# A change to a kernel

A Trainium2 kernel in Tile for eight cores. Each change is traced through the code before it is run; then its result is given, and at the end why.

## The inputs

From the reference program:

~~~python
kernel_name = 'mk_vit_tower_cls_d1_tok_img1024_r4_600986'
~~~

The reference program's inputs, by name, type and shape, before any split over the cores:

~~~text
x: bfloat16 [16, 512, 256, 4]
cls_tok: bfloat16 [1, 1, 256]
L0_tok_W0: bfloat16 [512, 256]
L0_tok_W1: bfloat16 [512, 256]
L0_tok_Wo: bfloat16 [256, 512]
L0_attn_w_q: bfloat16 [256, 256]
L0_attn_w_k: bfloat16 [256, 256]
L0_attn_w_v: bfloat16 [256, 256]
L0_attn_w_o: bfloat16 [256, 256]
L0_ffn_gate_w: bfloat16 [256, 8]
L0_ffn_gate_up_w: bfloat16 [8, 256, 1024]
L0_ffn_down_w: bfloat16 [8, 512, 256]
~~~

## The kernel

This version passes the check below.

~~~python
from contextlib import ExitStack
import concourse.bass as bass
import concourse.tile as tile
from concourse import mybir
from concourse.masks import make_identity
F32 = mybir.dt.float32
BF = mybir.dt.bfloat16
H16 = mybir.dt.float16
I32 = mybir.dt.int32
I16 = mybir.dt.int16
U32 = mybir.dt.uint32
ALU = mybir.AluOpType
ACTF = mybir.ActivationFunctionType
AX = mybir.AxisListType
NB = 15
PW = 130
NROW = 1026
RNDF = 12582912.0
RND16 = 1536.0
SAFE = 40.0
def input_shard_spec():
    return {"x": (("core_a", "core_b", "hbm"), None, None, None)}
def kernel(tc: tile.TileContext, ins: dict, outs: list) -> None:
    nc = tc.nc
    out = outs[0]
    x = ins["x"]
    V, S, G, T = nc.vector, nc.scalar, nc.gpsimd, nc.tensor
    st = ExitStack()
    with st:
        cp = st.enter_context(tc.sbuf_pool(name="const", bufs=1))
        bp = st.enter_context(tc.sbuf_pool(name="batch", bufs=2))
        wp = st.enter_context(tc.sbuf_pool(name="work", bufs=2))
        pss = st.enter_context(tc.psum_pool(name="pss", bufs=2))
        pso = st.enter_context(tc.psum_pool(name="pso", bufs=1))
        psa = st.enter_context(tc.psum_pool(name="psa", bufs=1))
        psm = st.enter_context(tc.psum_pool(name="psm", bufs=2))
        ist = ExitStack()
        ip = ist.enter_context(tc.sbuf_pool(name="init", bufs=1))
        def pm(shape, dt=F32):
            return psm.tile(shape, dt, name="pm")
        def pa(shape, dt=F32):
            return psa.tile(shape, dt, name="pa")
        def po_(shape, dt=F32):
            return pso.tile(shape, dt, name="po")
        def ps(shape, dt=F32):
            return pss.tile(shape, dt, name="sc")
        xbig = [ip.tile([128, 4, 256, 4], BF, name=f"xbig{b}") for b in range(2)]
        wraw = {}
        wall = ip.tile([128, 4, 2, 256], BF, name="wall")
        gw = cp.tile([128, 2, 8], BF, name="gw")
        clsr = cp.tile([2, 256], BF, name="clsr")
        def load(dst, src):
            nc.sync.dma_start(out=dst, in_=src)
        def load_x(h):
            load(xbig[0][:, 2 * h:2 * h + 2], x[0, h * 256:h * 256 + 256].rearrange("(t p) d e -> p t d e", p=128))
        def load_w(nm):
            wraw[nm] = ip.tile([128, 4, 256], BF, name=nm)
            load(wraw[nm][:], ins["L0_tok_" + nm][:, :].rearrange("(t p) d -> p t d", p=128))
        load_w("W0")
        load_x(0)
        load_w("W1")
        load_x(1)
        for i, nm in enumerate(("q", "k", "v")):
            load(wall[:, i], ins["L0_attn_w_" + nm][:, :].rearrange("(t p) d -> p t d", p=128))
        wraw["Wo"] = ip.tile([128, 2, 512], BF, name="Wo")
        load(wraw["Wo"][:], ins["L0_tok_Wo"][:, :].rearrange("(t p) e -> p t e", p=128))
        for k in range(2):
            load(clsr[k:k + 1], ins["cls_tok"][0])
        load(wall[:, 3], ins["L0_attn_w_o"][:, :].rearrange("(t p) d -> p t d", p=128))
        load(gw[:], ins["L0_ffn_gate_w"][:, :].rearrange("(t p) e -> p t e", p=128))
        load(xbig[1][:], x[1].rearrange("(t p) d e -> p t d e", p=128))
        gup = cp.tile([128, 8, 2, 1024], BF, name="gup")
        dwn = cp.tile([128, 8, 4, 256], BF, name="dwn")
        for e in range(0, 8, 2):
            load(gup[:, e:e + 2], ins["L0_ffn_gate_up_w"][e:e + 2].rearrange("e (t p) h -> p e t h", p=128))
            load(dwn[:, e:e + 2], ins["L0_ffn_down_w"][e:e + 2].rearrange("e (t p) d -> p e t d", p=128))
        idb = cp.tile([128, 128], BF, name="idb")
        make_identity(nc, idb[:])
        warm = cp.tile([1, 1], F32, name="warm")
        V.memset(warm[:], 0.0)
        S.activation(warm[:], warm[:], ACTF.Exp)
        idh = cp.tile([128, 128], H16, name="idh")
        V.tensor_copy(idh[:], idb[:])
        ones = cp.tile([128, 128], F32, name="ones")
        V.memset(ones[:], 1.0)
        onesq = cp.tile([128, 128], BF, name="onesq")
        V.memset(onesq[:], 1.0)
        mrnd = cp.tile([128, 1], F32, name="mrnd")
        V.memset(mrnd[:], -RND16)
        mhalf = cp.tile([128, 5], F32, name="mhalf")
        V.memset(mhalf[:], -0.5)
        hm4 = cp.tile([128, 4], F32, name="hm4")
        G.memset(hm4[:], 1.0)
        G.affine_select(out=hm4[:], in_=hm4[:], compare_op=ALU.is_ge, fill=0.0, base=0, pattern=[[-32, 4]], channel_multiplier=1)
        G.affine_select(out=hm4[:], in_=hm4[:], compare_op=ALU.is_ge, fill=0.0, base=31, pattern=[[32, 4]], channel_multiplier=-1)
        hsel = cp.tile([128, 4, 16], BF, name="hsel")
        G.memset(hsel[:], 0.0)
        for g in range(4):
            G.tensor_copy(hsel[:, g, 4 * g:4 * g + 4], hm4[:])
        mask16 = cp.tile([16, 16, 32], BF, name="mask16")
        G.memset(mask16[:], 1.0)
        G.affine_select(out=mask16[:], in_=mask16[:], compare_op=ALU.is_equal, fill=0.0, base=0, pattern=[[1, 16], [0, 32]],
                        channel_multiplier=-1)
        sel16 = cp.tile([16, 16, 32], BF, name="sel16")
        G.affine_select(out=sel16[:], in_=mask16[:], compare_op=ALU.is_equal, fill=0.0, base=-16, pattern=[[0, 16], [1, 32]],
                        channel_multiplier=0)
        wz = cp.tile([128, 512], BF, name="wz")
        V.memset(wz[:], 0.0)
        pw = pm([128, 512])
        for i in range(8):
            T.matmul(pw[:], wz[:, 0:128], wz[:], start=True, stop=True)
        Kmt = cp.tile([128, 2, 4, 512], BF, name="Km")
        V.memset(Kmt[:], 0.0)
        Km = [Kmt[:, 0], Kmt[:, 1]]
        def transpose_weight(src, nt, nk, name, eng, pm):
            dst = cp.tile([128, nk, nt * 128], BF, name=name)
            p = pm([128, nk, nt, 128], BF)
            for t_ in range(nt):
                for k in range(nk):
                    T.transpose(p[:, k, t_], src[:, t_, k * 128:(k + 1) * 128], idb[:])
            eng(dst[:].rearrange("p k e -> p (k e)"), p[:].rearrange("p k t e -> p (k t e)"))
            return dst
        W0T = transpose_weight(wraw["W0"], 4, 2, "W0T", V.tensor_copy, pa)
        W1T = transpose_weight(wraw["W1"], 4, 2, "W1T", V.tensor_copy, po_)
        def aff(eng, out_, in_, scale, bias=None):
            if eng is S:
                S.activation(out_, in_, ACTF.Identity, scale=scale, bias=0.0 if bias is None else bias)
            elif bias is None:
                eng.tensor_scalar(out_, in_, scale, None, ALU.mult)
            else:
                eng.tensor_scalar(out_, in_, scale, bias, ALU.mult, ALU.add)
        def copy(eng, out_, in_):
            (S.copy if eng is S else eng.tensor_copy)(out_, in_)
        def pow_rsqrt(dst, src, n):
            with tc.high_priority():
                G.tensor_tensor(dst, src, mhalf[:, 0:n], op=ALU.pow)
        def bcast_sum(wm, main, wc, cls, n):
            p = pm([128, n])
            T.matmul(p[:], wm, main, start=True, stop=False)
            T.matmul(p[:], wc, cls, start=False, stop=True)
            return p
        def quant_scales(mx, rmx, m, mean):
            a = wp.tile([128, 5], F32, name="qa")
            V.scalar_tensor_tensor(a[:], m, 127.0e5, rmx, op0=ALU.mult, op1=ALU.min)
            nb = wp.tile([128, 5], F32, name="qnb")
            V.tensor_tensor(nb[:], a[:], mean, op=ALU.mult)
            V.tensor_scalar(nb[:], nb[:], -1.0, RND16, ALU.mult, ALU.add)
            s = wp.tile([128, 5], F32, name="qs")
            V.tensor_tensor(s[:], mx, m, op=ALU.mult)
            V.tensor_scalar(s[:], s[:], 1e-5, 1.0 / 127.0, ALU.max, ALU.mult)
            return s, a, nb
        def recip127(mx):
            r = wp.tile([128, 5], F32, name="rmx")
            V.tensor_scalar(r[:], mx, 1e-30, 1.0 / 127.0, ALU.max, ALU.mult)
            V.reciprocal(r[:], r[:])
            return r
        def quantize(src, s, a, nb, eng):
            xq = wp.tile([128, 5, 256], BF, name="xq")
            for t_ in range(5):
                P = 128 if t_ < 4 else 1
                y = wp.tile([128, 256], H16, name="y", bufs=3)
                aff(eng[t_ % len(eng)], y[0:P], src[0:P, t_], a[0:P, t_:t_ + 1], nb[0:P, t_:t_ + 1])
                V.tensor_scalar(xq[0:P, t_], y[0:P], -RND16, s[0:P, t_:t_ + 1], ALU.add, ALU.mult)
            return xq
        def to_T(src, dst, engs):
            pc = pm([128, 2, 2], BF)
            for k in range(2):
                T.transpose(pc[:, k, 0:1], src[0:1, 4, k * 128:(k + 1) * 128], idb[0:1, 0:1])
            V.tensor_copy(dst[:, :, 512:513], pc[:, :, 0:1])
            for i, h in enumerate((0, 2)):
                p = pm([128, 2, 2, 128], BF)
                for t_ in range(2):
                    for k in range(2):
                        T.transpose(p[:, k, t_], src[:, h + t_, k * 128:(k + 1) * 128], idb[:])
                copy(engs[i], dst[:, :, h * 128:h * 128 + 256], p[:].rearrange("p k t e -> p k (t e)"))
        WT = {}
        def weight_means():
            asum = cp.tile([128, 4], F32, name="asum")
            for i in range(4):
                junk = ip.tile([128, 512], BF, name="junk", bufs=1)
                S.activation(junk[:], wall[:, i].rearrange("p t d -> p (t d)"), ACTF.Abs, accum_out=asum[:, i:i + 1])
            pas = pm([128, 4])
            T.matmul(pas[:], ones[:], asum[:], start=True, stop=True)
            wmean = cp.tile([128, 4], F32, name="wmean")
            V.tensor_scalar(wmean[:], pas[:], 1.0 / 65536.0, 1e-5, ALU.mult, ALU.max)
            wscale = cp.tile([128, 4], F32, name="wscale")
            V.reciprocal(wscale[:], wmean[:])
            cqk = cp.tile([128, 1], F32, name="cqk")
            V.tensor_scalar(cqk[:], wmean[:, 0:1], wmean[:, 1:2], 0.25, ALU.mult, ALU.mult)
            WT["mean"], WT["cqk"], WT["scale"] = wmean, cqk, wscale
            for nm in ("tq", "tk"):
                WT[nm] = cp.tile([128, 2, 16, 32], BF, name=nm)
                G.memset(WT[nm][:], 0.0)
            for nm in ("tv", "to"):
                WT[nm] = cp.tile([128, 2, 256], BF, name=nm)
        def ternary(i, eng):
            nm = ("tq", "tk", "tv", "to")[i]
            w1 = ip.tile([128, 512], F32, name="tw1")
            V.tensor_scalar(w1[:], wall[:, i].rearrange("p t d -> p (t d)"), WT["scale"][:, i:i + 1], 1.0, ALU.mult, ALU.min)
            w2 = ip.tile([128, 2, 256], H16, name="tw2", bufs=2)
            V.tensor_scalar(w2[:].rearrange("p t d -> p (t d)"), w1[:], -1.0, RND16, ALU.max, ALU.add)
            p = pm([128, 2, 2, 128], H16)
            for t_ in range(2):
                for k in range(2):
                    T.transpose(p[:, k, t_], w2[:, t_, k * 128:(k + 1) * 128], idh[:])
            if i < 2:
                dst, src = WT[nm][:, :, :, 0:16], p[:].rearrange("p k t (h r) -> p k (t h) r", r=16)
                for k in range(2):
                    shift(eng, dst[:, k], src[:, k])
            else:
                shift(eng, WT[nm][:].rearrange("p k e -> p (k e)"), p[:].rearrange("p k t e -> p (k t e)"))
        def shift(eng, dst, src):
            if eng is S:
                S.activation(dst, src, ACTF.Identity, bias=mrnd[:])
            else:
                V.tensor_scalar(dst, src, -RND16, None, ALU.add)
        B = [dict(), dict()]
        def front(b, pm):
            D = B[b]
            xT = ip.tile([128, 2, 512], BF, name="xT", bufs=2)
            for h in range(2):
                p = pm([128, 2, 2, 128], BF)
                for t_ in range(2):
                    for k in range(2):
                        T.transpose(p[:, k, t_], xbig[b][:, 2 * h + t_, k * 128:(k + 1) * 128, 0], idb[:])
                copy(V if b == 0 else S, xT[:, :, h * 256:h * 256 + 256], p[:].rearrange("p k t e -> p k (t e)"))
            D["xT"] = xT
        def phase1a(b):
            D = B[b]
            A_ = S if b == 0 else V
            xT = D["xT"]
            hid = ip.tile([128, 4, 512], BF, name="hid")
            for e in range(4):
                gu = ps([128, 2, 512]) if b == 0 else (po_([128, 512]), pa([128, 512]))
                gu = [gu[:, 0], gu[:, 1]] if b == 0 else [gu[0][:], gu[1][:]]
                for w_, W in enumerate((W0T, W1T)):
                    for k in range(2):
                        T.matmul(gu[w_], W[:, k, e * 128:(e + 1) * 128], xT[:, k], start=(k == 0), stop=(k == 1))
                gr = ip.tile([128, 512], BF, name="gr", bufs=2)
                S.activation(gr[:], gu[0], ACTF.Relu)
                V.tensor_tensor(hid[:, e], gu[1], gr[:], op=ALU.mult)
                yield 1.1
            H = D["H"]
            mv = bp.tile([128, 5, 2], F32, name="mv")
            mxn = bp.tile([128, 2, 5], F32, name="mxn")
            def rowstats(t0, t1):
                for t_ in range(t0, t1):
                    st6 = wp.tile([128, 6], F32, name="st6", bufs=3)
                    V.bn_stats(st6[:], H[:, t_])
                    V.bn_aggr(mv[:, t_], st6[:])
                V.tensor_reduce(mxn[:, 0, t0:t1], H[:, t0:t1], axis=AX.X, op=ALU.max)
                V.tensor_reduce(mxn[:, 1, t0:t1], H[:, t0:t1], axis=AX.X, op=ALU.min)
            rowstats(4, 5)
            yield 1.0
            for t2 in range(2):
                ph = (pm if b == 0 else (po_, pa)[t2])([128, 2, 256])
                for i in range(2):
                    t_ = t2 * 2 + i
                    for e in range(4):
                        T.matmul(ph[:, i], hid[:, e, t_ * 128:(t_ + 1) * 128], WT["o"][:, e], start=(e == 0), stop=(e == 3))
                copy(S, H[:, 2 * t2:2 * t2 + 2], ph[:])
                yield 1.0
                rowstats(2 * t2, 2 * t2 + 2)
                yield 2.2
            D["mv"], D["mxn"] = mv, mxn
        def phase1b(b):
            D = B[b]
            A_ = S if b == 0 else V
            H, mv, mxn = D["H"], D["mv"], D["mxn"]
            mean = mv[:, :, 0]
            ve = wp.tile([128, 5], F32, name="ve")
            V.tensor_scalar(ve[:], mv[:, :, 1], 1e-5, None, ALU.add)
            rstd = wp.tile([128, 5], F32, name="rstd")
            pow_rsqrt(rstd[:], ve[:], 5)
            vn = wp.tile([128, 5], F32, name="vn")
            V.reciprocal(vn[:], ve[:])
            V.tensor_tensor(vn[:], vn[:], mv[:, :, 1], op=ALU.mult)
            vs = wp.tile([128, 1], F32, name="vs")
            V.tensor_reduce(vs[:], vn[:, 0:4], axis=AX.X, op=ALU.add)
            mx = wp.tile([128, 5], F32, name="mx")
            V.tensor_tensor(mx[:], mxn[:, 0], mean, op=ALU.subtract)
            V.tensor_tensor(mxn[:, 1], mean, mxn[:, 1], op=ALU.subtract)
            V.tensor_tensor(mx[:], mx[:], mxn[:, 1], op=ALU.max)
            rmx = recip127(mx[:])
            yield 1.2
            pv = bcast_sum(ones[:], vs[:], ones[0:1], vn[0:1, 4:5], 1)
            rsb = wp.tile([128, 1], F32, name="rsb")
            V.tensor_scalar(rsb[:], pv[:], 1.0 / 513.0, 1e-5, ALU.mult, ALU.add)
            pow_rsqrt(rsb[:], rsb[:], 1)
            V.tensor_scalar(rstd[:], rstd[:], rsb[:], None, ALU.mult)
            s, a, nb = quant_scales(mx[:], rmx[:], rstd[:], mean)
            yield 2.0
            xq = quantize(H, s, a, nb, (S, V, S, V, V) if b == 0 else (V, V, S))
            yield 2.5
            xqT = bp.tile([128, 2, 513], BF, name="xqT")
            to_T(xq, xqT, (S, V) if b == 0 else (V, V))
            yield 1.5
            wmean, cqk = WT["mean"], WT["cqk"]
            QK = bp.tile([128, 2, 4, 513], BF, name="QK")
            Qt, Kt = QK[:, 0], QK[:, 1]
            pc = pm([128, 2, 4])
            for g in range(4):
                for w_, W in enumerate((WT["tq"], WT["tk"])):
                    for k in range(2):
                        T.matmul(pc[:, w_, g:g + 1], W[:, k, 4 * g:4 * g + 4].rearrange("p h r -> p (h r)"), xqT[:, k, 512:513],
                                 start=(k == 0), stop=(k == 1))
            V.tensor_scalar(Qt[:, :, 512], pc[:, 0], cqk[:], None, ALU.mult)
            V.tensor_copy(Kt[:, :, 512], pc[:, 1])
            yield 0.6
            for g in range(4):
                pp = ps([128, 2, 512]) if b == 0 else None
                pp = [pp[:, 0], pp[:, 1]] if b == 0 else [pm([128, 512])[:] for _ in range(2)]
                for w_, W in enumerate((WT["tq"], WT["tk"])):
                    for k in range(2):
                        T.matmul(pp[w_], W[:, k, 4 * g:4 * g + 4].rearrange("p h r -> p (h r)"), xqT[:, k, 0:512],
                                 start=(k == 0), stop=(k == 1))
                aff(V, Qt[:, g, 0:512], pp[0], cqk[:])
                copy(A_, Kt[:, g, 0:512], pp[1])
                yield 1.2
            sq = ip.tile([128, 4, 256, 4], BF, name="xbig0")[:].rearrange("p a b c -> p (a b c)").rearrange("p (w g c) -> p w g c", w=2, g=4)
            sqc = wp.tile([128, 2, 4], BF, name="sqc")
            for g in range(4):
                for w_ in range(2):
                    if b == 0 and w_ == 1:
                        S.activation(sq[:, w_, g], QK[:, w_, g, 0:512], ACTF.Square)
                    else:
                        V.tensor_tensor(sq[:, w_, g], QK[:, w_, g, 0:512], QK[:, w_, g, 0:512], op=ALU.mult)
            V.tensor_tensor(sqc[:], QK[:, :, :, 512], QK[:, :, :, 512], op=ALU.mult)
            n2 = wp.tile([16, 2], F32, name="n2")
            n2c = wp.tile([16, 2], F32, name="n2c")
            Vp = bp.tile([128, 4, 16, 32], BF, name="Vp")
            Vc = bp.tile([1, 16, 32], BF, name="Vc")
            G.memset(Vp[:, :, :, 17:32], 0.0)
            G.memset(Vc[:, :, 17:32], 0.0)
            G.memset(Vp[:, :, :, 16:17], 1.0)
            G.memset(Vc[:, :, 16:17], 1.0)
            for t2 in range(2):
                pp = pm([128, 2, 256])
                for i in range(2):
                    t_ = 2 * t2 + i
                    for k in range(2):
                        T.matmul(pp[:, i], xqT[:, k, t_ * 128:(t_ + 1) * 128], WT["tv"][:, k], start=(k == 0), stop=(k == 1))
                aff(A_, Vp[:, 2 * t2:2 * t2 + 2, :, 0:16], pp[:].rearrange("p i (h r) -> p i h r", r=16), wmean[:, 2:3])
                yield 0.8
            pq = pm([16, 2])
            for w_ in range(2):
                pn = pm([16, 512])
                for g in range(4):
                    T.matmul(pn[:], hsel[:, g], sq[:, w_, g], start=(g == 0), stop=(g == 3))
                    T.matmul(pq[:, w_:w_ + 1], hsel[:, g], sqc[:, w_, g:g + 1], start=(g == 0), stop=(g == 3))
                V.tensor_reduce(n2[:, w_:w_ + 1], pn[:], axis=AX.X, op=ALU.max)
            V.tensor_tensor(n2c[:], n2[:], pq[:], op=ALU.max)
            V.tensor_tensor(n2[:, 0:1], n2c[:, 0:1], n2c[:, 1:2], op=ALU.mult)
            V.tensor_scalar(n2[:, 0:1], n2[:, 0:1], SAFE * SAFE, None, ALU.is_gt)
            pb = pm([1, 1])
            T.matmul(pb[:], n2[:, 0:1], ones[0:16, 0:1], start=True, stop=True)
            flag = bp.tile([1, 1], I32, name="flag")
            V.tensor_scalar(flag[:], pb[:], 0.5, None, ALU.is_gt)
            yield 1.0
            pp = pm([1, 256])
            for k in range(2):
                T.matmul(pp[:], xqT[:, k, 512:513], WT["tv"][:, k], start=(k == 0), stop=(k == 1))
            aff(A_, Vc[:, :, 0:16], pp[:].rearrange("p (h r) -> p h r", r=16), wmean[0:1, 2:3])
            pp = pm([16, 512])
            T.matmul(pp[:], onesq[0:1, 0:16], Vc[:].rearrange("p h r -> p (h r)"), start=True, stop=True)
            vbd = bp.tile([16, 16, 32], BF, name="vbd")
            V.tensor_tensor(vbd[:].rearrange("p h r -> p (h r)"), pp[:], mask16[:].rearrange("p h r -> p (h r)"), op=ALU.mult)
            D.update(Qt=Qt, Kt=Kt, Vp=Vp, Vc=Vc, vbd=vbd, flag=flag)
            yield 1.0
        def guard(b):
            D = B[b]
            Qt, Kt = D["Qt"], D["Kt"]
            fl = nc.values_load(D["flag"][0:1, 0:1], min_val=0, max_val=1,
                                skip_runtime_bounds_check_because="a comparison result is 0 or 1")
            with tc.If(fl != 0):
                nm = wp.tile([128, 5, 16], BF, name="nm", bufs=1)
                with tc.For_i(0, 4) as g:
                    Kg = Kt[:, bass.ds(g, 1)].rearrange("p o c -> p (o c)")
                    for j in range(4):
                        qm = wp.tile([128, 513], BF, name="qm", bufs=1)
                        V.tensor_scalar(qm[:], Qt[:, bass.ds(g, 1)].rearrange("p o c -> p (o c)"), hm4[:, j:j + 1], None, ALU.mult)
                        for t_ in range(5):
                            P = 128 if t_ < 4 else 1
                            sc = pss.tile([128, 2, 512], F32, name="sc")
                            q = qm[:, t_ * 128:t_ * 128 + P]
                            T.matmul(sc[0:P, 0], q, Kg[:, 0:512], start=True, stop=True)
                            T.matmul(sc[0:P, 1, 0:1], q, Kg[:, 512:513], start=True, stop=True)
                            mm = wp.tile([128, 2], F32, name="mm")
                            V.tensor_reduce(mm[0:P, 0:1], sc[0:P, 0], axis=AX.X, op=ALU.max)
                            V.tensor_scalar(nm[0:P, t_, bass.ds(g * 4 + j, 1)], sc[0:P, 1, 0:1], mm[0:P, 0:1], -1.0, ALU.max, ALU.mult)
                nmT = wp.tile([16, 513], BF, name="nmT", bufs=1)
                for t_ in range(5):
                    P = 128 if t_ < 4 else 1
                    p = pm([16, 128], BF)
                    T.transpose(p[:, 0:P], nm[0:P, t_], idb[0:P, 0:P])
                    V.tensor_copy(nmT[:, t_ * 128:t_ * 128 + P], p[:, 0:P])
                for g in range(4):
                    sl = sel16[:, 4 * g:4 * g + 4].rearrange("p h r -> p (h r)")
                    for c0, n in ((0, 512), (512, 1)):
                        p = pm([128, 512])
                        T.matmul(p[:, 0:n], sl, nmT[:, c0:c0 + n], start=True, stop=True)
                        V.tensor_tensor(Qt[:, g, c0:c0 + n], Qt[:, g, c0:c0 + n], p[:, 0:n], op=ALU.add)
                    p = pm([128, 1])
                    T.matmul(p[:], sl, onesq[0:16, 0:1], start=True, stop=True)
                    one = wp.tile([128, 1], F32, name="one")
                    V.tensor_copy(one[:], p[:])
                    V.tensor_scalar(Kt[:, g], Kt[:, g], one[:], None, ALU.add)
        def attention(b):
            D = B[b]
            Qt, Kt, Vp, Vc, vbd, O = (D[n] for n in ("Qt", "Kt", "Vp", "Vc", "vbd", "O"))
            kbd = bp.tile([128, 4, 16], BF, name="kbd")
            qbd = bp.tile([128, 4, 4], BF, name="qbd")
            G.memset(kbd[:], 0.0)
            kq32 = wp.tile([128, 2, 4], F32, name="kq32")
            G.tensor_copy(kq32[:, 0], Kt[:, :, 512])
            G.tensor_copy(kq32[:, 1], Qt[:, :, 512])
            for g in range(4):
                G.tensor_scalar(kbd[:, g, 4 * g:4 * g + 4], hm4[:], kq32[:, 0, g:g + 1], None, ALU.mult)
                G.tensor_scalar(qbd[:, g], hm4[:], kq32[:, 1, g:g + 1], None, ALU.mult)
            eck = bp.tile([16, 512], BF, name="eck")
            mmx = D["mmx"] = bp.tile([128, 2, 5, 4], F32, name="mmx")
            st6 = D["st6"] = bp.tile([128, 5, 4, 6], F32, name="ost6")
            def cls_key():
                pck = pa([16, 512])
                for g in range(4):
                    T.matmul(pck[:], kbd[:, g], Qt[:, g, 0:512], start=(g == 0), stop=(g == 3))
                S.activation(eck[:], pck[:], ACTF.Exp)
            last = [None]
            def mask_keys(g):
                for j in range(4):
                    r = slice(32 * j, 32 * j + 32)
                    (V if g == 0 else G).tensor_copy(Km[g % 2][r, j], Kt[r, g, 0:512])
            def scores(u):
                g, kb, jj = u // 8, u // 2 % 4, u % 2
                sc = pss.tile([128, 2, 512], F32, name="sc")
                for i in range(2):
                    j = 2 * jj + i
                    last[0] = T.matmul(sc[:, i], Km[g % 2][:, j, kb * 128:(kb + 1) * 128], Qt[:, g, 0:512], start=True, stop=True)
                return sc
            def values(po, u, E, after):
                g, kb, jj = u // 8, u // 2 % 4, u % 2
                for i in range(2):
                    j = 2 * jj + i
                    mm = T.matmul(po[32 * j:32 * j + 32, :], Vp[:, kb, 4 * g + j], E[:, i], start=(kb == 0), stop=False, skip_group_check=True)
                    if after is not None:
                        queue_behind(mm, after)
            def evac(po, g):
                T.matmul(po[:], vbd[:, 4 * g:4 * g + 4].rearrange("p h r -> p (h r)"), eck[:], start=False, stop=True, skip_group_check=True)
                OT = wp.tile([128, 512], BF, name="OT")
                V.tensor_copy(OT[:], po[:])
                return OT
            def norm(OT, g):
                pt = pa([128, 4, 4, 32], BF)
                for t_ in range(4):
                    T.transpose(pt[:, t_].rearrange("p j r -> p (j r)"), OT[:, t_ * 128:(t_ + 1) * 128], idb[:])
                rc4 = wp.tile([128, 4, 4], F32, name="rc4")
                V.reciprocal(rc4[:], pt[:, :, :, 16])
                V.tensor_tensor(O[:, 0:4, 4 * g:4 * g + 4], pt[:, :, :, 0:16], rc4[:].unsqueeze(3).broadcast_to([128, 4, 4, 16]), op=ALU.mult)
                Og = O[:].rearrange("p t h r -> p t (h r)")[:, :, 64 * g:64 * g + 64]
                for t_ in range(4):
                    V.bn_stats(st6[:, t_, g], Og[:, t_])
                V.tensor_reduce(mmx[:, 0, 0:4, g], Og[:, 0:4], axis=AX.X, op=ALU.max)
                V.tensor_reduce(mmx[:, 1, 0:4, g], Og[:, 0:4], axis=AX.X, op=ALU.min)
            def cls_query():
                pcq = pa([128, 4, 16])
                for kb in range(4):
                    for g2 in range(4):
                        T.matmul(pcq[:, kb, 4 * g2:4 * g2 + 4], Kt[:, g2, kb * 128:(kb + 1) * 128], qbd[:, g2], start=True, stop=True)
                pcc = pa([1, 16])
                for g2 in range(4):
                    T.matmul(pcc[:, 4 * g2:4 * g2 + 4], Kt[:, g2, 512:513], qbd[:, g2], start=True, stop=True)
                ecq = wp.tile([128, 4, 16], BF, name="ecq")
                S.activation(ecq[:], pcq[:], ACTF.Exp)
                ecc = wp.tile([1, 16], BF, name="ecc")
                S.activation(ecc[:], pcc[:], ACTF.Exp)
                yield
                pcv = pa([16, 512])
                for kb in range(4):
                    T.matmul(pcv[:], ecq[:, kb], Vp[:, kb].rearrange("p h r -> p (h r)"), start=(kb == 0), stop=False)
                T.matmul(pcv[:], ecc[:], Vc[:].rearrange("p h r -> p (h r)"), start=False, stop=True)
                cvm = wp.tile([16, 512], BF, name="cvm", bufs=1)
                V.tensor_tensor(cvm[:], pcv[:], mask16[:].rearrange("p h r -> p (h r)"), op=ALU.mult)
                yield
                pco = pa([1, 16, 32])
                T.matmul(pco[:].rearrange("p h r -> p (h r)"), onesq[0:16, 0:1], cvm[:], start=True, stop=True)
                rc = wp.tile([1, 16], F32, name="rc")
                V.reciprocal(rc[:], pco[:, :, 16])
                V.tensor_tensor(O[0:1, 4], pco[:, :, 0:16], rc[:].unsqueeze(2).broadcast_to([1, 16, 16]), op=ALU.mult)
                yield
                Oc = O[:, 4].rearrange("p h r -> p (h r)")
                for g in range(4):
                    V.bn_stats(st6[:, 4, g], Oc[:, 64 * g:64 * g + 64])
                V.tensor_reduce(mmx[:, 0, 4], Oc.rearrange("p (g r) -> p g r", g=4), axis=AX.X, op=ALU.max)
                V.tensor_reduce(mmx[:, 1, 4], Oc.rearrange("p (g r) -> p g r", g=4), axis=AX.X, op=ALU.min)
                yield
            cq = cls_query()
            mask_keys(0)
            mask_keys(1)
            sc = [scores(0), scores(1)]
            po, OT = None, None
            for u in range(0, 32, 2):
                g = u // 8
                Es = []
                for i in range(2):
                    E = wp.tile([128, 2, 512], BF, name="E", bufs=4)
                    S.activation(E[:], sc.pop(0)[:], ACTF.Exp)
                    Es.append(E)
                    after = None
                    if u + i + 2 < 32:
                        sc.append(scores(u + i + 2))
                        after = last[0]
                if u == 2:
                    cls_key()
                if u % 8 == 0:
                    po = pso.tile([128, 512], F32, name="po")
                for i in range(2):
                    values(po, u + i, Es[i], after)
                if u % 8 == 6:
                    OT = evac(po, g)
                    if g < 2:
                        mask_keys(g + 2)
                if u >= 8 and u % 8 == 0:
                    norm(OT, g - 1)
                if u in (2, 4, 6, 10):
                    next(cq)
                yield 1.9
            norm(OT, 3)
        def post(b, help_):
            D = B[b]
            wmean = WT["mean"]
            O = D["O"][:].rearrange("p t h r -> p t (h r)")
            mmx, st6 = D["mmx"], D["st6"]
            A_ = help_
            ag = wp.tile([128, 2, 2], F32, name="ag")
            V.bn_aggr(ag[:, 0], st6[:, 0:4].rearrange("p t g s -> p (t g) s"))
            V.bn_aggr(ag[:, 1], st6[:, 4])
            V.tensor_tensor(mv2 := wp.tile([128, 2], F32, name="agm")[:], ag[:, :, 0], ag[:, :, 0], op=ALU.mult)
            V.tensor_tensor(ag[:, :, 1], ag[:, :, 1], mv2, op=ALU.add)
            mxn = wp.tile([128, 2, 5], F32, name="mxn")
            V.tensor_reduce(mxn[:, 0], mmx[:, 0], axis=AX.X, op=ALU.max)
            V.tensor_reduce(mxn[:, 1], mmx[:, 1], axis=AX.X, op=ALU.min)
            yield 0.8
            pv = bcast_sum(w4[:], ag[:, 0], w1c[0:1], ag[0:1, 1], 2)
            mom = wp.tile([128, 2], F32, name="mom")
            V.tensor_copy(mom[:], pv[:])
            rsb = wp.tile([128, 1], F32, name="rsb")
            V.tensor_tensor(rsb[:], mom[:, 0:1], mom[:, 0:1], op=ALU.mult)
            V.scalar_tensor_tensor(rsb[:], mom[:, 1:2], 1e-5, rsb[:], op0=ALU.add, op1=ALU.subtract)
            pow_rsqrt(rsb[:], rsb[:], 1)
            mx = wp.tile([128, 5], F32, name="mx")
            V.tensor_scalar(mx[:], mxn[:, 0], mom[:, 0:1], None, ALU.subtract)
            V.tensor_scalar(mxn[:, 1], mxn[:, 1], mom[:, 0:1], None, ALU.subtract)
            V.scalar_tensor_tensor(mx[:], mxn[:, 1], -1.0, mx[:], op0=ALU.mult, op1=ALU.max)
            rmx = recip127(mx[:])
            s, a, nb = quant_scales(mx[:], rmx[:], rsb[:].broadcast_to([128, 5]), mom[:, 0:1].broadcast_to([128, 5]))
            yield 2.2
            xq = quantize(O, s, a, nb, (A_, V))
            yield 2.2
            xoT = bp.tile([128, 2, 513], BF, name="xqT")
            to_T(xq, xoT, (A_, V))
            yield 1.2
            H = D["H"]
            mv = wp.tile([128, 5, 2], F32, name="mv")
            ve = wp.tile([128, 5], F32, name="ve")
            rstd = wp.tile([128, 5], F32, name="rstd")
            def rowstats(t_):
                st = wp.tile([128, 6], F32, name="st6", bufs=3)
                V.bn_stats(st[:], H[:, t_])
                V.bn_aggr(mv[:, t_], st[:])
            pp = pm([2, 256])
            for k in range(2):
                T.matmul(pp[:], xoT[:, k, 512:513].broadcast_to([128, 2]), WT["to"][:, k], start=(k == 0), stop=(k == 1))
            V.scalar_tensor_tensor(H[0:2, 4], pp[:], wmean[0:2, 3:4], H[0:2, 4], op0=ALU.mult, op1=ALU.add)
            for t2 in range(2):
                pp = pm([128, 2, 256])
                for i in range(2):
                    t_ = 2 * t2 + i
                    for k in range(2):
                        T.matmul(pp[:, i], xoT[:, k, t_ * 128:(t_ + 1) * 128], WT["to"][:, k], start=(k == 0), stop=(k == 1))
                V.scalar_tensor_tensor(H[:, 2 * t2:2 * t2 + 2], pp[:], wmean[:, 3:4], H[:, 2 * t2:2 * t2 + 2], op0=ALU.mult, op1=ALU.add)
                for i in range(2):
                    rowstats(2 * t2 + i)
                if t2 == 0:
                    rowstats(4)
                V.tensor_scalar(ve[:, 2 * t2:2 * t2 + 2], mv[:, 2 * t2:2 * t2 + 2, 1], 1e-5, None, ALU.add)
                pow_rsqrt(rstd[:, 2 * t2:2 * t2 + 2], ve[:, 2 * t2:2 * t2 + 2], 2)
                yield 1.8
            V.tensor_scalar(ve[:, 4:5], mv[:, 4:5, 1], 1e-5, None, ALU.add)
            pow_rsqrt(rstd[:, 4:5], ve[:, 4:5], 1)
            xp = D["xp"][:].bitcast(BF)
            for t_ in range(5):
                P = 128 if t_ < 4 else 2
                V.tensor_scalar(xp[0:P, t_, 0, 0:256], H[0:P, t_], mv[0:P, t_, 0:1], rstd[0:P, t_:t_ + 1], ALU.subtract, ALU.mult)
            yield 1.6
            x2T = bp.tile([128, 2, 513], BF, name="xqT")
            to_T(xp[:, :, 0, 0:256], x2T, (A_, V))
            for t_ in range(4):
                G.tensor_copy(xp[:, t_, 1, 0:256], xp[:, t_, 0, 0:256])
            yield 1.2
            pr = pm([128, 5, 8])
            for t_ in range(5):
                for k in range(2):
                    lhs = x2T[:, k, t_ * 128:(t_ + 1) * 128] if t_ < 4 else x2T[:, k, 512:513].broadcast_to([128, 128])
                    T.matmul(pr[:, t_], lhs, gw[:, k], start=(k == 0), stop=(k == 1))
            lg = wp.tile([128, 5, 8], F32, name="lg")
            V.tensor_copy(lg[:], pr[:])
            m8 = wp.tile([128, 5, 8], F32, name="m8")
            ix = wp.tile([128, 5, 8], U32, name="ix")
            for t_ in range(5):
                V.max(m8[:, t_], lg[:, t_])
                V.max_index(ix[:, t_], m8[:, t_], lg[:, t_])
            ixf = wp.tile([128, 2, 5], F32, name="ixf")
            V.tensor_copy(ixf[:], ix[:, :, 0:2].rearrange("p t k -> p k t"))
            oh = wp.tile([128, 2, 5, 8], F32, name="oh")
            V.tensor_tensor(oh[:], iota8[:].unsqueeze(1).unsqueeze(1).broadcast_to([128, 2, 5, 8]),
                            ixf[:].unsqueeze(3).broadcast_to([128, 2, 5, 8]), op=ALU.is_equal)
            m = wp.tile([128, 5, 8], BF, name="m")
            V.tensor_tensor(m[:], oh[:, 0], oh[:, 1], op=ALU.add)
            yield 2.0
            rk = pm([128, 5, 8])
            for t_ in range(4):
                T.matmul(rk[:, t_ + 1:5], onesq[:], m[:, t_:t_ + 1].broadcast_to([128, 4 - t_, 8]), start=(t_ == 0), stop=False,
                         skip_group_check=True)
            T.matmul(rk[:, 0:4], tri[:], m[:, 0:4], start=False, stop=True, skip_group_check=True)
            wk = wp.tile([128, 2, 5], F32, name="wk")
            V.tensor_tensor(wk[:, 1], m8[:, :, 1], m8[:, :, 0], op=ALU.subtract)
            S.activation(wk[:, 1], wk[:, 1], ACTF.Exp)
            ne = wp.tile([128, 8], F32, name="ne")
            V.tensor_tensor(ne[:], rk[:, 4], m[:, 4], op=ALU.add)
            V.tensor_scalar(ne[:], ne[:], 63.5, 1.0 / 128.0, ALU.add, ALU.mult)
            V.tensor_scalar(ne[:], ne[:], RNDF, None, ALU.add)
            V.tensor_scalar(ne[:], ne[:], -RNDF, None, ALU.add)
            inc = wp.tile([128, 8], F32, name="inc")
            V.tensor_tensor_scan(inc[:], ones[:, 0:8], ne[:], 0.0, op0=ALU.mult, op1=ALU.add)
            base = wp.tile([128, 8], F32, name="base")
            V.tensor_tensor(base[:], inc[:], ne[:], op=ALU.subtract)
            sb = wp.tile([128, 5, 8], F32, name="sb")
            V.scalar_tensor_tensor(sb[:], base[:].unsqueeze(1).broadcast_to([128, 5, 8]), 128.0, rk[:], op0=ALU.mult, op1=ALU.add)
            V.tensor_tensor(oh[:], oh[:], sb[:].unsqueeze(1).broadcast_to([128, 2, 5, 8]), op=ALU.mult)
            slot = wp.tile([128, 2, 5], F32, name="slot")
            V.tensor_reduce(slot[:], oh[:], axis=AX.X, op=ALU.add)
            sloti = wp.tile([128, 2, 5], I32, name="sloti")
            V.tensor_copy(sloti[:], slot[:])
            V.tensor_scalar(wk[:, 0], wk[:, 1], 1.0, 2.0, ALU.add, ALU.mult)
            V.reciprocal(wk[:, 0], wk[:, 0])
            V.tensor_tensor(wk[:, 1], wk[:, 1], wk[:, 0], op=ALU.mult)
            V.tensor_copy(D["xp"][:, 0:4, :, 129], wk[:, :, 0:4].rearrange("p k t -> p t k"))
            seen = []
            for t_ in range(4):
                for k in range(2):
                    scatter(xs_d[b], sloti[:, k, t_:t_ + 1], D["xp"][:, t_, k], seen)
            yield 3.0
            slc = wp.tile([2, 2, 2], F32, name="slc")
            V.tensor_tensor(slc[:, 0], slot[0:2, :, 4], id2[:], op=ALU.mult)
            V.tensor_tensor(slc[:, 1], wk[0:2, :, 4], id2[:], op=ALU.mult)
            slr = wp.tile([2, 2], F32, name="slr")
            V.tensor_reduce(slr[:], slc[:], axis=AX.X, op=ALU.add)
            slci = wp.tile([2, 1], I32, name="slci")
            V.tensor_copy(slci[:], slr[:, 0:1])
            V.tensor_copy(D["xp"][0:2, 4, 0, 129:130], slr[:, 1:2])
            scatter(xs_d[b], slci[:], D["xp"][0:2, 4, 0], seen)
            cmp = wp.tile([1, NB, 8], F32, name="cmp")
            V.tensor_tensor(cmp[:], inc[0:1].unsqueeze(1).broadcast_to([1, NB, 8]), iotaj[:].unsqueeze(2).broadcast_to([1, NB, 8]), op=ALU.is_le)
            ej = wp.tile([1, NB], F32, name="ej")
            V.tensor_reduce(ej[:], cmp[:], axis=AX.X, op=ALU.add)
            eji = bp.tile([1, NB], I32, name="eji")
            V.tensor_scalar(eji[:], ej[:], 7.0, None, ALU.min)
            D["eji"] = eji
            yield 8.0
        def queue_behind(later, earlier):
            tc.add_manual_dep(later.ins, earlier.ins.name, mybir.DependencyInfo(mybir.DependencyClass.NoSync, mybir.DependencyReason.DATA),
                              reason="four column tiles of the array side by side")
        def scatter(dst, idx, src, seen):
            i_ = G.indirect_dma_start(out=dst[:, :], out_offset=bass.IndirectOffsetOnAxis(ap=idx, axis=0), in_=src, in_offset=None)
            for o_ in seen:
                tc.declare_no_dep(i_.ins, o_.ins, reason="rows of two scatters are distinct")
            seen.append(i_)
        def experts(b):
            D = B[b]
            eji = D["eji"]
            xsc = []
            for j0 in range(0, NB, 5):
                c_ = lp.tile([128, 5, PW], F32, name="xsb", bufs=4)
                nc.sync.dma_start(out=c_[:], in_=xs_d[b][j0 * 128:(j0 + 5) * 128].rearrange("(j p) c -> p j c", p=128))
                xsc += [c_[:, i] for i in range(5)]
            seen = []
            def tr(j):
                pt = po_([128, 2, 128], BF)
                for k in range(2):
                    T.transpose(pt[:, k], xsc[j].bitcast(BF)[:, k * 128:(k + 1) * 128], idb[:])
                xj = lp.tile([128, 2, 128], BF, name="xj", bufs=3)
                V.tensor_copy(xj[:], pt[:])
                return xj
            def gate_up(j, xj):
                er = nc.values_load(eji[0:1, j:j + 1], engines=[mybir.EngineType.PE], min_val=0, max_val=7,
                                    skip_runtime_bounds_check_because="the value is clamped to 0..7 above")
                gu = pss.tile([128, 2, 512], F32, name="sc")
                for w_ in range(2):
                    for f in range(4):
                        for k in range(2):
                            c0 = w_ * 512 + f * 128
                            T.matmul(gu[:, w_, f * 128:(f + 1) * 128], gup[:, bass.ds(er, 1), k, c0:c0 + 128].rearrange("p o c -> p (o c)"),
                                     xj[:, k], start=(k == 0), stop=(k == 1))
                th = lp.tile([128, 512], H16, name="th")
                S.activation(th[:], gu[:, 0], ACTF.Tanh, scale=0.5)
                gp = lp.tile([128, 512], BF, name="gp")
                V.scalar_tensor_tensor(gp[:], th[:], 1.0, gu[:, 0], op0=ALU.add, op1=ALU.mult)
                up = lp.tile([128, 512], BF, name="up")
                S.copy(up[:], gu[:, 1])
                hm = lp.tile([128, 4, 128], BF, name="hm", bufs=3)
                V.tensor_tensor(hm[:].rearrange("p f n -> p (f n)"), gp[:], up[:], op=ALU.mult)
                return er, hm
            def down(j, er, hm):
                pd = pa([128, 256])
                for f in range(4):
                    T.matmul(pd[:], hm[:, f], dwn[:, bass.ds(er, 1), f].rearrange("p o d -> p (o d)"), start=(f == 0), stop=(f == 3))
                ys = lp.tile([128, 256], BF, name="ys", bufs=2)
                aff(S, ys[:], pd[:], xsc[j][:, 129:130])
                scatter(yb_d[b], xsc[j].bitcast(I32)[:, 128:129], ys[:], seen)
            xj = {0: tr(0), 1: tr(1)}
            g_ = {}
            yield 1.0
            for j in range(NB + 2):
                if j < NB:
                    g_[j] = gate_up(j, xj.pop(j))
                if j + 2 < NB:
                    xj[j + 2] = tr(j + 2)
                if j >= 2:
                    down(j - 2, *g_.pop(j - 2))
                yield 1.7
        def finish(b):
            D = B[b]
            H = D["H"]
            ylc = lp.tile([1, 2, 256], BF, name="ylc", bufs=1)
            nc.sync.dma_start(out=ylc[:], in_=yb_d[b][1024:1026].rearrange("(o k) d -> o k d", o=1))
            yl = []
            for h in range(2):
                y_ = lp.tile([128, 2, 2, 256], BF, name="yl", bufs=2)
                nc.sync.dma_start(out=y_[:], in_=yb_d[b][h * 512:h * 512 + 512].rearrange("(t p k) d -> p t k d", p=128, k=2))
                yl.append(y_)
            yield 3.0
            minec = ylc[:, 0]
            V.tensor_tensor(H[0:1, 4], H[0:1, 4], ylc[:, 0], op=ALU.add)
            V.tensor_tensor(minec, H[0:1, 4], ylc[:, 1], op=ALU.add)
            everyc = lp.tile([1, 8, 256], BF, name="everyc", bufs=1)
            mine, every = [], []
            for h in range(2):
                m_ = lp.tile([128, 512], BF, name="mine", bufs=2)
                Hh = H[:, 2 * h:2 * h + 2]
                for k in range(2):
                    V.tensor_tensor(Hh if k == 0 else m_[:].rearrange("p (t d) -> p t d", d=256), Hh, yl[h][:, :, k], op=ALU.add)
                mine.append(m_)
                every.append(lp.tile([128, 8, 512], BF, name="every", bufs=1)[:] if h == 0 else Kmt[:].rearrange("p a b c -> p (a b) c"))
            yield 3.0
            with tc.collective(replica_groups=[list(range(8))], shared_outs=[every[0], every[1], everyc[:]], sems=2) as cc:
                n = [cc.remote_dma_broadcast_einops(every[h], mine[h][:], remote_sem=cc.sems[h], repeat="R p f -> S p R f") for h in range(1)]
                n1 = cc.remote_dma_broadcast_einops(every[1], mine[1][:], remote_sem=cc.sems[1], repeat="R p f -> S p R f")
                n1 += cc.remote_dma_broadcast_einops(everyc[:], minec, remote_sem=cc.sems[1], repeat="R p f -> S p R f")
                cc.wait_inc(cc.sems[0], n[0], acquire=[every[0]])
                cc.wait_inc(cc.sems[1], n1, acquire=[every[1], everyc[:]])
            for h in range(2):
                for r in range(8):
                    nc.sync.dma_start(out=out[2 * r + b, 1 + 256 * h:257 + 256 * h].rearrange("(t p) d -> p t d", p=128),
                                      in_=every[h][:, r].rearrange("p (t d) -> p t d", d=256))
            nc.sync.dma_start(out=out.rearrange("(r b) s d -> b s r d", b=2)[b, 0:1], in_=everyc[:])
            yield 6.0
        def run(*streams):
            live = [[s, g] for s, g in ((x_ if isinstance(x_, tuple) else (0.0, x_)) for x_ in streams)]
            while live:
                c_ = min(live, key=lambda l_: l_[0])
                try:
                    c_[0] += next(c_[1])
                except StopIteration:
                    live.remove(c_)
        def chain(*gens):
            for g_ in gens:
                yield from g_
        for b in range(2):
            Ht = bp.tile([128, 5, 256], F32, name="H")
            G.memset(Ht[:, 4], 0.0)
            G.tensor_copy(Ht[0:2, 4], clsr[:])
            Ot = bp.tile([128, 5, 16, 16], F32, name="O")
            G.memset(Ot[:, 4], 0.0)
            B[b].update(H=Ht, O=Ot)
        front(0, pm)
        weight_means()
        WT["o"] = transpose_weight(wraw["Wo"], 2, 4, "WoT", V.tensor_copy, pa)
        run(phase1a(0))
        for i in range(3):
            ternary(i, V)
        run(phase1b(0))
        front(1, pa)
        run(phase1a(1))
        ternary(3, V)
        iota8 = cp.tile([128, 8], F32, name="iota8")
        iota8i = cp.tile([128, 8], I32, name="iota8i")
        G.iota(iota8i[:], pattern=[[1, 8]], base=0, channel_multiplier=0)
        G.tensor_copy(iota8[:], iota8i[:])
        iotaj = cp.tile([1, NB], F32, name="iotaj")
        iotaji = cp.tile([1, NB], I32, name="iotaji")
        G.iota(iotaji[:], pattern=[[1, NB]], base=0, channel_multiplier=0)
        G.tensor_copy(iotaj[:], iotaji[:])
        tri = cp.tile([128, 128], BF, name="tri")
        G.affine_select(out=tri[:], in_=onesq[:], compare_op=ALU.is_gt, fill=0.0, base=0, pattern=[[1, 128]], channel_multiplier=-1)
        id2 = cp.tile([2, 2], F32, name="id2")
        G.tensor_copy(id2[:], idb[0:2, 0:2])
        w4 = cp.tile([128, 128], F32, name="w4")
        G.memset(w4[:], 4.0 / 513.0)
        w1c = cp.tile([1, 128], F32, name="w1c")
        G.memset(w1c[:], 1.0 / 513.0)
        zs = ip.tile([128, 4, 256, 4], BF, name="xbig0")[:].rearrange("p a b c -> p (a b c)").bitcast(F32)[:, 0:NB * PW].rearrange("p (j c) -> p j c", c=PW)
        G.memset(zs, 0.0)
        G.iota(zs.bitcast(I32)[:, :, 128:129], pattern=[[128, NB], [0, 1]], base=NROW, channel_multiplier=1)
        xs_d = [nc.dram_tensor(f"xs{b}", [NB * 128, PW], F32) for b in range(2)]
        yb_d = [nc.dram_tensor(f"yb{b}", [NROW + NB * 128, 256], BF) for b in range(2)]
        for b in range(2):
            nc.sync.dma_start(out=xs_d[b].rearrange("(j p) c -> p j c", p=128), in_=zs)
            xp = cp.tile([128, 5, 2, PW], F32, name=f"xp{b}")
            for k in range(2):
                G.iota(xp[:].bitcast(I32)[:, 0:4, k, 128:129], pattern=[[256, 4], [0, 1]], base=k, channel_multiplier=2)
            G.iota(xp[:].bitcast(I32)[0:2, 4, 0, 128:129], pattern=[[0, 1]], base=1024, channel_multiplier=1)
            B[b].update(xp=xp)
        guard(0)
        run(phase1b(1))
        run(attention(0))
        ist.close()
        lp = st.enter_context(tc.sbuf_pool(name="late", bufs=2, reuse_waits="tile"))
        guard(1)
        run(post(0, V))
        run(attention(1))
        run(post(1, S))
        run(experts(0))
        with tc.manual_schedule(engines={mybir.EngineType.PE, mybir.EngineType.Activation, mybir.EngineType.DVE}):
            run(experts(1), (6.0, finish(0)))
        run(finish(1))
~~~

## The check

Each version is built for the chip and then run in the instruction-level simulator with its race detector on. The run must end, and the outputs must be finite and agree with the reference within bounds. A version can fail by a data race, a semaphore race, a deadlock, NaN or inf, wrong values, a read of memory that it has not written, or a refusal by the build. The simulator fills memory that was never written with NaN and refuses most reads of bytes that still belong to an earlier tile. Tile gives a tile its slot at its first write; tiles of one tag take their slots in the order in which the code first writes them, while other ready work may be reordered; a deadlock over slots is found when the kernel is built. The race detector takes semaphore waits and drains, with what follows from them, as order. Queue order serves between TensorE's matmuls and transposes, except in the row-tile case below; on another engine it does not order a compute instruction's write after an earlier compute instruction's read, whatever the distance. It also counts as data races, when nothing orders them, two engines on one PSUM bank and 32-partition quadrant, reads included; two matmuls from different row tiles of one tiling mode into one bank and quadrant; and two Pool instructions in which different Q7 cores both read or both write the same 16 partitions, the cores being counted from each operand's start partition. A wait on an engine's compute instruction covers its earlier compute instructions. Most reads of SBUF or PSUM bytes last written under another tensor's name are refused, padding included.

## Change 1, to the kernel above

~~~diff
--- before.py
+++ after.py
@@ -679,54 +679,60 @@
             D = B[b]
             eji = D["eji"]
             xsc = []
-            for j0 in range(0, NB, 5):
-                c_ = lp.tile([128, 5, PW], F32, name="xsb", bufs=4)
-                nc.sync.dma_start(out=c_[:], in_=xs_d[b][j0 * 128:(j0 + 5) * 128].rearrange("(j p) c -> p j c", p=128))
-                xsc += [c_[:, i] for i in range(5)]
+            for j0 in range(0, NB, 3):
+                c_ = lp.tile([128, 3, PW], F32, name="xsb", bufs=6)
+                nc.sync.dma_start(out=c_[:], in_=xs_d[b][j0 * 128:(j0 + 3) * 128].rearrange("(j p) c -> p j c", p=128))
+                xsc += [c_[:, i] for i in range(3)]
             seen = []
-            def tr(j):
-                pt = po_([128, 2, 128], BF)
-                for k in range(2):
-                    T.transpose(pt[:, k], xsc[j].bitcast(BF)[:, k * 128:(k + 1) * 128], idb[:])
-                xj = lp.tile([128, 2, 128], BF, name="xj", bufs=3)
-                V.tensor_copy(xj[:], pt[:])
-                return xj
+            def transposes(jx, jh, hm):
+                pt = po_([128, 6, 128], BF)
+                xj = hT = None
+                if jx < NB:
+                    for k in range(2):
+                        T.transpose(pt[:, k], xsc[jx].bitcast(BF)[:, k * 128:(k + 1) * 128], idb[:])
+                    xj = lp.tile([128, 2, 128], BF, name="xj", bufs=3)
+                    V.tensor_copy(xj[:], pt[:, 0:2])
+                if hm is not None:
+                    for f in range(4):
+                        T.transpose(pt[:, 2 + f], hm[:, f * 128:(f + 1) * 128], idb[:])
+                    hT = lp.tile([128, 4, 128], BF, name="hT")
+                    S.copy(hT[:], pt[:, 2:6])
+                return xj, hT
             def gate_up(j, xj):
                 er = nc.values_load(eji[0:1, j:j + 1], engines=[mybir.EngineType.PE], min_val=0, max_val=7,
                                     skip_runtime_bounds_check_because="the value is clamped to 0..7 above")
                 gu = pss.tile([128, 2, 512], F32, name="sc")
                 for w_ in range(2):
-                    for f in range(4):
-                        for k in range(2):
-                            c0 = w_ * 512 + f * 128
-                            T.matmul(gu[:, w_, f * 128:(f + 1) * 128], gup[:, bass.ds(er, 1), k, c0:c0 + 128].rearrange("p o c -> p (o c)"),
-                                     xj[:, k], start=(k == 0), stop=(k == 1))
+                    for k in range(2):
+                        T.matmul(gu[:, w_], xj[:, k], gup[:, bass.ds(er, 1), k, w_ * 512:w_ * 512 + 512].rearrange("p o c -> p (o c)"),
+                                 start=(k == 0), stop=(k == 1))
                 th = lp.tile([128, 512], H16, name="th")
                 S.activation(th[:], gu[:, 0], ACTF.Tanh, scale=0.5)
                 gp = lp.tile([128, 512], BF, name="gp")
                 V.scalar_tensor_tensor(gp[:], th[:], 1.0, gu[:, 0], op0=ALU.add, op1=ALU.mult)
                 up = lp.tile([128, 512], BF, name="up")
                 S.copy(up[:], gu[:, 1])
-                hm = lp.tile([128, 4, 128], BF, name="hm", bufs=3)
-                V.tensor_tensor(hm[:].rearrange("p f n -> p (f n)"), gp[:], up[:], op=ALU.mult)
+                hm = lp.tile([128, 512], BF, name="hm")
+                V.tensor_tensor(hm[:], gp[:], up[:], op=ALU.mult)
                 return er, hm
-            def down(j, er, hm):
+            def down(j, er, hT):
                 pd = pa([128, 256])
                 for f in range(4):
-                    T.matmul(pd[:], hm[:, f], dwn[:, bass.ds(er, 1), f].rearrange("p o d -> p (o d)"), start=(f == 0), stop=(f == 3))
+                    T.matmul(pd[:], hT[:, f], dwn[:, bass.ds(er, 1), f].rearrange("p o d -> p (o d)"), start=(f == 0), stop=(f == 3))
                 ys = lp.tile([128, 256], BF, name="ys", bufs=2)
-                aff(S, ys[:], pd[:], xsc[j][:, 129:130])
+                aff(V, ys[:], pd[:], xsc[j][:, 129:130])
                 scatter(yb_d[b], xsc[j].bitcast(I32)[:, 128:129], ys[:], seen)
-            xj = {0: tr(0), 1: tr(1)}
-            g_ = {}
+            xj = {0: transposes(0, 0, None)[0], 1: transposes(1, 0, None)[0]}
+            g_, h_ = {}, {}
             yield 1.0
-            for j in range(NB + 2):
+            for j in range(NB + 3):
                 if j < NB:
                     g_[j] = gate_up(j, xj.pop(j))
-                if j + 2 < NB:
-                    xj[j + 2] = tr(j + 2)
-                if j >= 2:
-                    down(j - 2, *g_.pop(j - 2))
+                jh = j - 2 if 0 <= j - 2 < NB else None
+                if jh is not None or j + 2 < NB:
+                    xj[j + 2], h_[j - 2] = transposes(j + 2, jh, None if jh is None else g_[jh][1])
+                if j >= 3:
+                    down(j - 3, g_.pop(j - 3)[0], h_.pop(j - 3))
                 yield 1.7
         def finish(b):
             D = B[b]
~~~

### Trace

1. The hunks, in the diff's order.
 - Row loads: `xsb` goes from 3 tiles of 5 blocks (`bufs=4`) to 5 tiles of 3 blocks (`bufs=6`).
 - `tr` becomes `transposes`: one PSUM tile `pt` [128, 6, 128] BF under tag `po` (one slot). Slices 0:2 feed `xj` through `V.tensor_copy`, and slices 2:6 feed a new SBUF tile `hT` through `S.copy`.
 - `gate_up`: the operands are swapped, 4 matmuls of 512 columns instead of 16 of 128.
 - `hm` becomes [128, 512] and loses `bufs=3`, so it takes the default of `lp`, two slots.
 - `down` reads `hT`, and the scaling into `ys` moves from S to V.
 - Loop: `NB + 3` trips, `down` three trips behind, hidden transposes two trips behind.

2. Row loads. `range(0, 15, 3)` gives j0 = 0, 3, 6, 9, 12, and 3 views each give 15 entries in `xsc`. The last load covers rows 1536 to 1920, which is `NB * 128`. Six slots hold one batch's five tiles. The second batch's later tiles wait for tiles whose last readers are in `experts(0)`, run earlier. Bytes per partition: 4 × 2600 before, 6 × 1560 now, a saving of about 1 KiB. `hm` drops 1 KiB and `hT` adds 2 KiB, so the total is about level. Space closes.

3. Shapes in `gate_up`. Stationary `xj[:, k]` is [128 d, 128 tokens] and the moving slice is [128 d, 512], so the output is [128 tokens, 512], 2 KiB in F32, exactly one bank. `start=(k == 0)` opens one group per bank, and `gu[:, 0]` and `gu[:, 1]` lie in different banks. Each of the four transposes of `hm` turns 128 hidden columns into partitions, so `hT[:, f]` is [hidden, tokens] and `dwn[..., f]` matches it by `(t p)`. The product is [tokens, 256], as before. Values agree.

4. `pt` takes 6 × 128 × 2 = 1536 bytes, inside one bank. The transposes write BF into a BF tile with unit step and even runs, which is legal. They never accumulate, so clearing the bank's written bits costs nothing. S and V may both read PSUM, and `hT` and `xj` are in SBUF. `aff(V, ys[:], pd[:], ...)` has one PSUM tensor input and an F32 scalar in SBUF. These are legal.

5. Loop ends. Trip 0: `jh` is None, xj[2] is made and h_[-2] is None. Trip 2: hm(0) is transposed. Trip 3: `down(0)` pops h_[0]. Trip 13: `jx = 15` skips the xj half, jh = 11. Trip 16: jh = 14. Trip 17: nothing to transpose, `down(14)`. Every key popped was stored. `hT`: trip j writes hT(j-2) before `down` reads hT(j-3), two live, two slots. That suffices.

6. Lifetimes of `hm`. In trip j, `gate_up(j)` writes hm(j), and only afterwards does `transposes(j + 2, j - 2, ...)` read hm(j-2). Three are live in code order: j-2, j-1, j. There are two slots. At trip 2, hm(0) and hm(1) hold both, so hm(2) needs hm(0)'s release, and its last readers are the four `T.transpose(pt[:, 2 + f], hm...)` of that same trip. Question: can those run before hm(2) is written?

7. What those transposes need: hm(0), written in trip 0, and `pt`, whose slot comes free after the previous trip's copies. Within the trip, `pt[:, 0:2]` is first written by PE, then read by `V.tensor_copy(xj[:], pt[:, 0:2])`, then `pt[:, 2 + f]` is written by PE. The bytes differ but the bank is the same, 1536 bytes in one 2 KiB bank, over all four quadrants. Tile orders two engines on the same bank within one tensor, so the hidden transposes wait for the V copy into xj(4). The order is also needed: the Trainium skill's page on PSUM says a TensorE write and a VectorE read on one bank and quadrant at once raise a collision.

8. The chain at trip 2 is therefore: V write of hm(2) → waits for PE transposes of hm(0) → wait for V copy of xj(4). In code order on V, the hm(2) multiply stands in `gate_up(2)`, before the xj(4) copy in `transposes(4, 0, ...)`.

9. `experts(0)` is run outside any manual block. There the V copy of xj(4) is ready work: its slot (three for `xj`) and its PE inputs do not depend on hm(2). The scheduler may place it ahead of the blocked multiply, then the transposes of hm(0), then release the slot. No cycle is forced there.

10. `experts(1)` runs under `with tc.manual_schedule(engines={PE, Activation, DVE})`. By its name and arguments this holds those engines to code order; its implementation is not printed. With V held to code order, the xj(4) copy cannot pass the hm(2) multiply. V waits at hm(2) for a slot; PE has done the gate and up matmuls of trip 2 and the two xj transposes, and stops before the transposes of hm(0) for want of the V copy; the V copy is behind hm(2). The cycle closes, whatever the engine speeds. The interleaved `finish(0)` stream removes none of its edges.

11. Does the earlier layout have this cycle? There `hm` had three slots, so hm(j) waited on `down(j - 3)`, already issued in trip j-1. And `down` read `hm` directly with no `pt` half between. The third slot was what kept hm(j) free of its own trip, and that is the slot dropped.

12. Remaining places. The S read of `pt[:, 2:6]` and the V read of `pt[:, 0:2]` share a bank; the hidden transposes stand between them and are ordered against both. `er` now lives one trip longer on PE; the register limit is not printed. Scatter indices still come from `xsc`, unchanged. `ys` has two slots, written by V and released by the Pool DMA, so no backward edge arises.

13. Weighing. Values, shapes, space and the first loop hold. The fault expected first is the slot cycle on `hm` against the shared bank of `pt` in `experts(1)`, trip 2, found when the build gives out slots. It rests on the manual block keeping code order on DVE; if it allowed reordering, the version would likely pass. The forecast is a deadlock.

Verdict before the run: it deadlocks (chance of passing: 14 in 100).

### Result

The version deadlocked.

~~~text
concourse.bass_interp.DeadlockException: Deadlock detected!
Tile hm_3171 (needed by I-3172, InstTensorTensor from kernel.py::716) is waiting for a slot of tag 'hm' (without tag= or offset=, a tile's tag is its name) of pool 'late' (bufs=2); all of that tag's slots are held by hm_3129, hm_3150.
If the tiles on a line above must be live at the same time, raise bufs= for their tag or give some of them another tag.
Core 0, ins I-3177, InstTensorCopy from kernel.py::694 deadlocked waiting for instruction I-3172, InstTensorTensor from kernel.py::716 to start in instruction I-3177
Core 0, ins I-3178, InstMatmult from kernel.py::697 deadlocked waiting for instruction I-3177, InstTensorCopy from kernel.py::694 to complete in instruction I-3178
Core 0, ins I-3179, InstMatmult from kernel.py::697 deadlocked waiting for instruction I-3177, InstTensorCopy from kernel.py::694 to complete in instruction I-3179
Core 0, ins I-3179, InstMatmult from kernel.py::697 deadlocked waiting for instruction I-3178, InstMatmult from kernel.py::697 to start in instruction I-3179
Core 0, ins I-3180, InstMatmult from kernel.py::697 deadlocked waiting for instruction I-3179, InstMatmult from kernel.py::697 to start in instruction I-3180
Core 0, ins I-3181, InstMatmult from kernel.py::697 deadlocked waiting for instruction I-3178, I
~~~

## Trying a fix

Trace steps 6 to 10 found it: hm_3171 waits at I-3172 with hm_3129 and hm_3150 holding both slots; copy I-3177 stands behind it, and transposes I-3178 onward wait for that copy. A repair must issue the old tile's transposes before the new hm write; reordering needs no space.

~~~diff
--- before.py
+++ after.py
@@ -727,9 +727,9 @@
             yield 1.0
             for j in range(NB + 3):
-                if j < NB:
-                    g_[j] = gate_up(j, xj.pop(j))
                 jh = j - 2 if 0 <= j - 2 < NB else None
                 if jh is not None or j + 2 < NB:
                     xj[j + 2], h_[j - 2] = transposes(j + 2, jh, None if jh is None else g_[jh][1])
+                if j < NB:
+                    g_[j] = gate_up(j, xj.pop(j))
                 if j >= 3:
                     down(j - 3, g_.pop(j - 3)[0], h_.pop(j - 3))
~~~

Now hm(j) takes the slot of hm(j-2), whose transposes precede it in code. The three xj slots hold j, j+1 and j+2, the last replacing j-1, already used. The hT slots still free one trip earlier, so every slot wait points backwards. Space and values are unchanged. A third hm slot would add 1 KiB to a nearly full SBUF. What remains is a hidden fault, such as PE registers for the four live er values. Chance of passing: 86 in 100.

The patched version passed the check.

The run confirms that the hidden transposes issued before `gate_up(j)` break the ring; the patched version was not run on a chip. The patch cures the fault and keeps the whole change. It gives up issuing the gate and up matmuls ahead of those transposes. "A repair must issue" them first is false: `bufs=3` on `hm` would also break the ring, since `hm(j)` would wait for transposes issued in trip j-1. Whether that third slot fits in SBUF beside six `xsb` slots was not tried.

## Why change 1 failed

The deciding rule is in the message: a tile waits while all slots of its tag are held. The same-bank ordering is Tile's. Before the change `hm` had three slots, and `down` of trip j-1 had already read the tile whose slot was needed, with no `pt` half between.

On a chip. The build stops while the instructions are being ordered, so no program exists and nothing reaches a chip.

The trace in hindsight. Steps 6 to 8 and 10 decided it. Step 10 rested on the unprinted implementation of `manual_schedule`. The message's wait for the multiply "to start" shows that the vector engine was held to code order where the ring closed; that this was inside the manual block stays likely, since the message does not name the call. Step 9's view that `experts(0)` may reorder its way past the cycle is not run separately.

Step 12's doubt over `er` living one trip longer is settled by the pass: the patched version keeps that longer life and builds.

To carry over. When a software-pipelined loop moves a tile's last reader to later in the trip that writes a newer tile of the tag, count the live tiles at the write, in code order. Under a manual schedule, check too whether the releasing reader waits, here through a shared PSUM tile, on work queued behind that write.
